# A change to a kernel

A Trainium2 kernel in raw Bass. Each change is traced through the code before it is run; then its result is given, and at the end why.

## The inputs

The reference program's inputs, by name, type and shape:

~~~text
x: float32 [4, 512, 128]
ctx_1024: float32 [4, 77, 128]
mask_Bx1xSxS2_if1: int32 [4, 1, 512, 77]
mask_1x1xSxS2_if1: int32 [1, 1, 512, 77]
g_xattn: float32 [2]
g_ffn: float32 [2]
L0_xattn_Wq: float32 [128, 128]
L0_xattn_bq: float32 [128]
L0_xattn_Wk: float32 [128, 128]
L0_xattn_bk: float32 [128]
L0_xattn_Wv: float32 [128, 128]
L0_xattn_bv: float32 [128]
L0_xattn_Wo: float32 [128, 128]
L0_xattn_bo: float32 [128]
L0_ffn_gate_w: float32 [8, 128]
L0_ffn_up_w: float32 [8, 128, 128]
L0_ffn_up_b: float32 [8, 128]
L0_ffn_down_w: float32 [8, 128, 128]
L0_ffn_down_b: float32 [8, 128]
L0_ffn_sh_up_w: float32 [128, 128]
L0_ffn_sh_up_b: float32 [128]
L0_ffn_sh_down_w: float32 [128, 128]
L0_ffn_sh_down_b: float32 [128]
L1_xattn_w_q: float32 [128, 128]
L1_xattn_w_k: float32 [128, 128]
L1_xattn_w_v: float32 [128, 128]
L1_xattn_w_o: float32 [128, 128]
L1_ffn_ln1_weight: float32 [128]
L1_ffn_ln1_bias: float32 [128]
L1_ffn_ln2_weight: float32 [128]
L1_ffn_ln2_bias: float32 [128]
L1_ffn_qkv_weight: float32 [256, 128]
L1_ffn_proj_weight: float32 [128, 128]
L1_ffn_router_weight: float32 [128, 8]
L1_ffn_moe_w1: float32 [8, 128, 512]
L1_ffn_moe_w2: float32 [8, 512, 128]
~~~

## The kernel

This version passes the check below. Parts that the changes do not touch are left out, as marked.

~~~python
import concourse.bass as bass
from concourse import mybir
from contextlib import ExitStack
B, S, D, P = 4, 512, 128, 128
TPB = S // P
NT = B * TPB
H, DK, KEYS = 16, 8, 77
HK = H * KEYS
HG = 4
NKC = 3
CR = -(-4 * KEYS // NKC)
CSTART = [0, CR, 4 * KEYS - CR]
NCH = HG * NKC
GROUPS = [(0, 6), (6, 6), (12, 4)]
NA = 2 * B
E = 8
CAP = -(-(B * S * 2 * 5) // (E * 4))
XT_TILES = CAP // P
FC = 4
KV = 8
BANK = 512
SCALE = float(DK) ** -0.5
FAR = float(4 * E * CAP)
def shape_constants():
    import numpy as np
    p = np.arange(P)
    d = np.arange(D)
    vmask = np.zeros((P, NKC, D))
    for i, c0 in enumerate(CSTART):
        new = p + c0 >= (CSTART[i - 1] + CR if i else 0)
        vmask[:, i, :] = ((p[:, None] + c0) // KEYS == d // DK % 4) & new[:, None] & (p < CR)[:, None]
    parts = {
        "ident": np.eye(P),
        "hmask": (p[:, None] // DK == np.arange(H)) * SCALE,
        "vmask": vmask.reshape(P, NKC * D),
        "dest": 2 * (P * np.arange(NT)[None, :, None] + p[:, None, None]) + np.arange(2),
        "iota": np.broadcast_to(np.arange(E), (P, E)),
        "before": p[:, None] < p,
        "ones": np.ones((P, P)),
    }
    at, start = {}, 0
    parts["dest"] = parts["dest"].reshape(P, 2 * NT)
    for k, a in parts.items():
        at[k] = (start, start + a.shape[1])
        start += a.shape[1]
    return np.ascontiguousarray(np.concatenate(list(parts.values()), 1).astype(np.float32)), at
def gated_layers_kernel(nc, x, ctx_t, mask_b, mask_1, consts, at, sq, gate, up_w, down_w, cols, rows_b,
                        down_rows, gates, qkv_t, router, moe_w1, moe_w2, out):
    f32, bf16, i32, u32 = mybir.dt.float32, mybir.dt.bfloat16, mybir.dt.int32, mybir.dt.uint32
    ALU, ACT, AX = mybir.AluOpType, mybir.ActivationFunctionType, mybir.AxisListType
    ds = bass.ds
    SLOTS = range(B + 7)
    NU = E + 1
    def chunks_of(k, p):
        tau, j = divmod(3 * TPB * k + p - 4, 3)
        if tau < 0 or tau >= TPB * NA or p in (4, 5):
            return []
        return [(tau, i) for i in ((0, 1, 2) if p == 6 else (j,))]
    U0 = 3
    def mix(k):
        return k - 2 if 0 <= k - 2 < B else None
    def inner(k):
        return k - 6 if 0 <= k - 6 < B else None
    def tail(k):
        return k - 7 if 0 <= k - 7 < B else None
    def done(k):
        return k - 1 if 1 <= k <= NA else None
    def coming(k):
        return k + 1 if k + 1 < NA else None
    TAKER = dict(flipA="A", flipM="A", proj="V", gate="V", flipQ="A", prep="V", qkva="A", qkvb="A", flipX="A",
                 flipC="A", router="V", flipP="A", rank="V", out="V", q="A")
    def places(k):
        at = dict(flipA=0, flipM=0, proj=1, gate=1, flipQ=2, prep=3, qkva=3, qkvb=4, flipX=4, flipC=5, router=5,
                  flipP=6, rank=6, out=8, q=9,
                  num=4, den=5, zstats=0, xq=1, hidden=1, xl=2, attended=6, iscores=6, iexp=7, rin=5, rout=7, resid=8,
                  ivals=9, norm=10)
        if k == NA:
            at.update(qkvb=6, flipX=7, out=7, router=8, rank=9, iscores=7, iexp=8, rin=9, rout=10, ivals=9, resid=7, norm=8)
        if k == NA + 1:
            at.update(flipX=5, router=6, rank=7, iscores=5, iexp=5, rin=6, ivals=7, rout=8)
        return at
    uses = ["prep0", "flipP0", "q0"]
    slot_of = dict.fromkeys(uses, 0)
    for k in SLOTS:
        batch = dict(flipA=tail(k), flipM=mix(k), proj=tail(k), gate=mix(k), flipQ=inner(k), prep=coming(k), qkva=inner(k),
                     qkvb=inner(k), flipX=tail(k), flipC=mix(k), router=tail(k), flipP=coming(k), out=done(k), rank=tail(k),
                     q=coming(k))
        for n in sorted((n for n in batch if batch[n] is not None), key=lambda n: places(k)[n]):
            uses.append(f"{n}{batch[n]}")
            slot_of[uses[-1]] = k
    M, BANK_OF, TAKEN, BEFORE = {}, {}, {}, {}
    taken, last = {"A": 0, "V": 0}, {}
    for i, use in enumerate(uses):
        ring = 1 if mix(slot_of[use]) is not None else 2 if slot_of[use] < 2 else 3
        bank, taker = i % ring, TAKER[use.rstrip("0123456789")]
        taken[taker] += 1
        M[use], BANK_OF[use], TAKEN[use], BEFORE[use] = i, bank, (taker, taken[taker]), last.get(bank)
        last[bank] = use
    FIRST_Y = [u for u in uses if BANK_OF[u] == 2][0]
    U_BEFORE = [u for u in uses if BANK_OF[u] == 1 and slot_of[u] < 2][-1]
    ctx = ExitStack()
    with ctx:
        def sb(name, shape, dt=f32):
            return ctx.enter_context(nc.sbuf_tensor(name, shape, dt))
        def sem(name):
            return ctx.enter_context(nc.semaphore(name))
        slot_x = nc.dram_tensor("slot_x", [E * CAP, D + 1], f32, kind="Internal").ap()
        token_y = nc.dram_tensor("token_y", [2 * NT * P, D], f32, kind="Internal").ap()
        X = sb("X", [P, NT, D])
        Z = sb("Z", [P, NT, D])
        QKV = sb("QKV", [P, B, TPB * KV, 4 * DK])
        XL = sb("XL", [P, 2, NT, D + 1])
        CST = sb("CST", [P, consts.shape[1]])
        SQ = sb("SQ", [P, 10, D])
        GATE = sb("GATE", [P, E])
        RT = sb("RT", [P, E])
        UPW = sb("UPW", [P, NU, P])
        DNW = sb("DNW", [P, E, D])
        QKVT = sb("QKVT", [P, 2 * D])
        COLS = sb("COLS", [P, cols.shape[1]])
        ROWS = sb("ROWS", [P, 2, D])
        DB = sb("DB", [E + 1, D])
        TG = sb("TG", [P, 4])
        CTX = sb("CTX", [P, B, KEYS])
        CTX4 = sb("CTX4", [P, B, 4, KEYS])
        KT = sb("KT", [P, KEYS])
        KEXP = sb("KEXP", [P, 2, HK])
        BVM = sb("BVM", [P, NKC, D])
        VX = sb("VX", [P, 3, NKC, D])
        MZB = sb("MZB", [P, NT, KEYS], i32)
        MZ1 = sb("MZ1", [P, TPB, KEYS], i32)
        ANY = sb("ANY", [P, 2])
        ANYI = sb("ANYI", [1, 2], i32)
        NEG = sb("NEG", [P, 2])
        HALF = sb("HALF", [P, TPB])
        BEFB = sb("BEFB", [P, P], bf16)
        ONEB = sb("ONEB", [P, P], bf16)
        ST = sb("ST", [P, 2, TPB, 6])
        MV = sb("MV", [P, 2, TPB, 2])
        VE = sb("VE", [P, 2, TPB])
        RS = sb("RS", [P, 2, TPB])
        XP = sb("XP", [P, TPB, D])
        XM = sb("XM", [P, TPB, D])
        XQ = sb("XQ", [P, TPB, D])
        FP = sb("FP", [P, S])
        FM = sb("FM", [P, S])
        FQ = sb("FQ", [P, S])
        FA = sb("FA", [P, S])
        FR = sb("FR", [P, S])
        OF = sb("OF", [P, S])
        QT = sb("QT", [P, 2, S])
        MX = sb("MX", [P, H])
        PR = sb("PR", [P, 3, HK])
        PT = sb("PT", [P, NCH, S])
        RD = sb("RD", [P, S])
        XR = sb("XR", [P, TPB, D])
        GBO = sb("GBO", [P, D])
        LG = sb("LG", [P, NT, E])
        M8 = sb("M8", [P, NT, E])
        I8 = sb("I8", [P, NT, E], u32)
        IF = sb("IF", [P, NT, 2])
        OH = sb("OH", [P, 2, NT, E])
        LM = sb("LM", [P, TPB, E])
        EX = sb("EX", [P, TPB, E])
        CM = sb("CM", [P, TPB, E + 1])
        CW = sb("CW", [P, TPB, E])
        DN = sb("DN", [P, TPB])
        RC = sb("RC", [P, TPB])
        CMT = sb("CMT", [E + 1, S])
        SL = sb("SL", [P, 2, S])
        YA = sb("YA", [P, TPB, D])
        AO = sb("AO", [P, TPB, D])
        PRD = sb("PRD", [P, B, S])
        XE = sb("XE", [P, 2, XT_TILES, D + 1])
        DEST = sb("DEST", [P, 2, XT_TILES], u32)
        W1 = sb("W1", [P, 2, FC * P])
        W2 = sb("W2", [P, 2, FC, D])
        SC = sb("SC", [P, B, TPB * H])
        SM = sb("SM", [P, TPB * H])
        SR = sb("SR", [P, TPB * H])
        CB = sb("CB", [P, 2 * NT, E], bf16)
        RK = sb("RK", [P, NT, E])
        TK = sb("TK", [P, 2, TPB, E])
        SLT = sb("SLT", [P, 3, 2, TPB])
        KEEP = sb("KEEP", [P, 2, NT])
        DNW1 = sb("DNW1", [P, NT])
        WT = sb("WT", [P, 2, NT])
        SCI = sb("SCI", [P, NT, 2], u32)
        SPARE = sb("SPARE", [P, 4])
        ZERO = sb("ZERO", [P, D + 1])
        pt_flat = PT[:, :, :].rearrange("p a k -> p (a k)")
        GT = [pt_flat[:, i * FC * CAP:(i + 1) * FC * CAP].rearrange("p (f n) -> p f n", f=FC) for i in range(2)]
        XT = KEXP[:, :, :].rearrange("p a k -> p (a k)")[:, 0:2 * CAP].rearrange("p (i n) -> p i n", i=2)
        YS = PRD[:, :, :].rearrange("p t k -> p (t k)")[:, 0:2 * CAP].rearrange("p (i c d) -> p i c d", i=2, d=D)
        GA = QKV[:, :, :, :].rearrange("p s n d -> p (s n d)").rearrange("p (t k d) -> p t k d", t=NT, k=2)
        def const(name, rows=P):
            return CST[0:rows, at[name][0]:at[name][1]]
        ident = const("ident")
        vmask = const("vmask").rearrange("p (i d) -> p i d", i=NKC)
        col = {n: COLS[:, i:i + 1] for i, n in enumerate(
            ["bq0", "bk0", "zero", "ln1w", "ln1b", "ln2w", "ln2b"] + [f"up{e}" for e in range(NU)])}
        S0, S1, T_, NUM, DEN, U_, Y_, M_ = [ctx.enter_context(nc.psum_tensor(n, [P, BANK], f32))
                                            for n in ("S0", "S1", "T", "NUM", "DEN", "U", "Y", "M")]
        SBK = [S0, S1]
        def sems(text):
            return [sem(n) for n in text.split()]
        small_loaded, masks_loaded, att_loaded, x_loaded, rest_loaded, ffn_loaded, w_loaded0, w_loaded1 = sems(
            "small_loaded masks_loaded att_loaded x_loaded rest_loaded ffn_loaded w_loaded0 w_loaded1")
# ... lines 209 to 212 left out
        kt_ready, kexp_ready, vx_ready, xr_ready, dve_done, var_ready, rstd_ready = sems(
            "kt_ready kexp_ready vx_ready xr_ready dve_done var_ready rstd_ready")
        xp_ready, xm_ready, xq_ready, xl_ready, xl2_ready, m_ready, act_took, dve_took = sems("xp_ready xm_ready xq_ready xl_ready xl2_ready m_ready act_took dve_took")
        scores_ready, scores_taken, probs_ready, ptrans_ready, pt_ready, pv_ready, o_ready = sems(
            "scores_ready scores_taken probs_ready ptrans_ready pt_ready pv_ready o_ready")
        x_updated, z_ready, exp_in, exp_out, comb_ready, up_ready, silu_ready, down_ready, y_taken = sems(
            "x_updated z_ready exp_in exp_out comb_ready up_ready silu_ready down_ready y_taken")
        in_scores, in_exp, ao_ready, top_in, top_exp, cb_ready, slots_ready, scattered = sems(
            "in_scores in_exp ao_ready top_in top_exp cb_ready slots_ready scattered")
        xe_loaded0, xe_loaded1, xe_flipped, xt_ready, eup_ready, gelu_ready, edown_ready, ye_ready, dests_ready = sems(
            "xe_loaded0 xe_loaded1 xe_flipped xt_ready eup_ready gelu_ready edown_ready ye_ready dests_ready")
# ... lines 224 to 227 left out
        xe_loaded, w_loaded = [xe_loaded0, xe_loaded1], [w_loaded0, w_loaded1]
        def headed(ap, n):
            return ap.rearrange("p (h k) -> p h k", h=n)
        def xs(b):
            return X[:, b * TPB:(b + 1) * TPB, :].rearrange("p t d -> p (t d)")
        def bank(use):
            return [M_, U_, Y_][BANK_OF[use]]
        def took(eng, use):
            taker, n = TAKEN[use]
            eng.wait_ge(act_took if taker == "A" else dve_took, n)
        def wait(eng, semaphore, value):
            if value > 0:
                eng.wait_ge(semaphore, value)
        block = ctx.enter_context(nc.Block())
        @block.sync
        def _(sp):
# ... lines 244 to 257 left out
            sp.dma_start(QKVT[:, :], qkv_t).then_inc(ffn_loaded, 16)
            sp.dma_start(RT[:, :], router).then_inc(ffn_loaded, 16)
            sp.wait_ge(zero_ready, 1)
            sp.dma_start(slot_x.rearrange("(p q) d -> p q d", p=P),
                         ZERO[:, :].unsqueeze(1).broadcast_to([P, E * CAP // P, D + 1])).then_inc(slots_blank, 16)
            half_y = token_y.rearrange("(i p q) d -> i p q d", i=2, p=P)
            for i in range(2):
                sp.dma_start(half_y[i], ZERO[:, 0:D].unsqueeze(1).broadcast_to([P, NT, D])).then_inc(y_blank, 16)
            for i in range(2):
                sp.dma_start(W1[:, i, :], moe_w1[:, i]).then_inc(w_loaded[i], 16)
                sp.dma_start(W2[:, i, :, :], moe_w2[:, i]).then_inc(w_loaded[i], 16)
            sp.wait_ge(scattered, 16 * 2 * NT)
            slots = slot_x.rearrange("(e c p) d -> p e c d", c=XT_TILES, p=P)
            for i in range(2):
                sp.dma_start(XE[:, i, :, :], slots[:, i]).then_inc(xe_loaded[i], 16)
            with sp.Fori(0, E // 2 - 1) as pair:
                for i in range(2):
                    nxt = ds(pair * 2 + (2 + i), 1)
                    sp.wait_ge(xe_flipped, pair * 2 + (i + 1))
                    sp.wait_ge(dests_ready, pair * 2 + (i + 1))
                    sp.dma_start(XE[:, i:i + 1, :, :], slots[:, nxt]).then_inc(xe_loaded[i], 16)
                    sp.wait_ge(edown_ready, pair * 2 + (i + 1))
                    sp.dma_start(W1[:, i:i + 1, :], moe_w1[:, nxt]).then_inc(w_loaded[i], 16)
                    sp.dma_start(W2[:, i:i + 1, :, :], moe_w2[:, nxt]).then_inc(w_loaded[i], 16)
            for i in range(2):
                sp.wait_ge(y_out[i], 16 * XT_TILES * (E // 2))
            for s in range(B):
                sp.dma_start(GA[:, s * TPB:(s + 1) * TPB, :, :],
                             token_y[2 * s * S:2 * (s + 1) * S, :].rearrange("(t p j) d -> p t j d", p=P, j=2)).then_inc(gathered[s], 16)
            for s in range(B):
                sp.wait_ge(final_ready, s + 1)
                sp.dma_start(out[s * S:(s + 1) * S, :].rearrange("(t p) d -> p t d", p=P),
                             X[:, s * TPB:(s + 1) * TPB, :]).then_inc(out_stored, 16)
            sp.wait_ge(out_stored, 16 * B)
        @block.gpsimd
        def _(pool):
            nc.gpsimd.memset(HALF[:, :], -0.5)
            nc.gpsimd.memset(NEG[:, 0:1], -60000.0)
            nc.gpsimd.memset(NEG[:, 1:2], -1e9)
            nc.gpsimd.memset(CM[:, :, E:E + 1], 1.0)
            nc.gpsimd.memset(CB[:, 0:NT, :], 0.0)
            nc.gpsimd.memset(ZERO[:, D:D + 1], FAR)
            nc.gpsimd.memset(ZERO[:, 0:D], 0.0).then_inc(zero_ready, 1)
            norms = [0]
            def rstd():
                n = norms[0]
                norms[0] += 1
                pool.wait_ge(var_ready, n + 1)
                nc.gpsimd.tensor_tensor(RS[:, n % 2, :], VE[:, n % 2, :], HALF[:, :], ALU.pow).then_inc(rstd_ready, 1)
            def keys(k):
                pool.wait_ge(kt_ready, k + 1)
                wait(pool, scores_ready, 3 * TPB * (k - 1))
                nc.gpsimd.tensor_tensor(headed(KEXP[:, k % 2, :], H), KT[:, :].unsqueeze(1).broadcast_to([P, H, KEYS]),
                                        const("hmask").unsqueeze(2).broadcast_to([P, H, KEYS]), ALU.mult).then_inc(kexp_ready, 1)
            pool.wait_ge(zero_ready, 1)
            rstd()
            pool.wait_ge(small_loaded, 16 * 5)
            nc.gpsimd.tensor_copy(CTX4[:, :, :, :], CTX[:, :, :].unsqueeze(2).broadcast_to([P, B, 4, KEYS])).then_inc(ctx4_ready, 1)
            for i in range(NKC):
                ins = nc.gpsimd.tensor_tensor(BVM[:, i, :], vmask[:, i, :], ROWS[:, 1, :], ALU.mult)
            ins.then_inc(consts_ready, 1)
            keys(0)
            pool.wait_ge(masks_loaded, 32)
            nc.gpsimd.tensor_scalar(MZB[:, :, :], MZB[:, :, :], 0.0, None, ALU.is_equal)
            nc.gpsimd.tensor_scalar(MZ1[:, :, :], MZ1[:, :, :], 0.0, None, ALU.is_equal).then_inc(maskz_ready, 1)
            pool.wait_ge(tanh_ready, 1)
            nc.gpsimd.tensor_scalar(GBO[:, :], ROWS[:, 0, :], TG[:, 0:1], None, ALU.mult).then_inc(gbo_ready, 1)
            nc.gpsimd.tensor_copy(BEFB[:, :], const("before"))
            nc.gpsimd.tensor_copy(ONEB[:, :], const("ones")).then_inc(pool_ready, 1)
            for j in range(2):
                ins = nc.gpsimd.tensor_copy(XL[:, j, :, D], const("dest").rearrange("p (t j) -> p t j", j=2)[:, :, j])
            ins.then_inc(dest_ready, 1)
            pool.wait_ge(dest_ready, 1)
            pool.wait_ge(slots_blank, 16)
            pool.wait_ge(gbo_ready, 1)
            pool.wait_ge(x_loaded, 16)
            pool.wait_ge(rest_loaded, 16)
            for k in SLOTS:
                if inner(k) is not None:
                    rstd()
                if tail(k) is not None:
                    rstd()
                if coming(k) is not None:
                    rstd()
                    keys(k + 1)
                if 1 <= k <= B:
                    b = k - 1
                    if b:
                        took(pool, f"out{b - 1}")
                    nc.gpsimd.tensor_tensor(XR[:, :, :], X[:, b * TPB:(b + 1) * TPB, :],
                                            GBO[:, :].unsqueeze(1).broadcast_to([P, TPB, D]), ALU.add).then_inc(xr_ready, 1)
                if done(k) is not None:
                    rstd()
                if tail(k) is not None:
                    T = slice(tail(k) * TPB, (tail(k) + 1) * TPB)
                    pool.wait_ge(xl_ready, tail(k) + 1)
                    nc.gpsimd.tensor_copy(XL[:, 1, T, 0:D], XL[:, 0, T, 0:D]).then_inc(xl2_ready, 1)
                    pool.wait_ge(xl2_ready, tail(k) + 1)
                    pool.wait_ge(slots_ready, tail(k) + 1)
                    for T in range(tail(k) * TPB, (tail(k) + 1) * TPB):
                        for j in range(2):
                            nc.gpsimd.indirect_dma_start(
                                out=slot_x, out_offset=bass.IndirectOffsetOnAxis(ap=SCI[:, T, j:j + 1], axis=0),
                                in_=XL[:, j, T, :], in_offset=None, bounds_check=E * CAP - 1, oob_is_err=False).then_inc(scattered, 16)
            def passed(c):
                return nc.gpsimd.tensor_tensor(SPARE[:, c:c + 1], HALF[:, 0:1], HALF[:, 0:1], ALU.mult)
            pool.wait_ge(y_blank, 32)
            nc.gpsimd.memset(SPARE[:, :], 0.0).then_inc(ys_free, 2)
            pool.wait_ge(ys_free, 2)
            with pool.Fori(0, E // 2) as pair:
                for i in range(2):
                    pool.wait_ge(xe_loaded[i], pair * 16 + 16)
                    passed(0)
                    nc.gpsimd.tensor_copy(DEST[:, i, :], XE[:, i, :, D]).then_inc(dests_ready, 1)
                    pool.wait_ge(dests_ready, pair * 2 + (i + 1))
                    passed(1)
                    pool.wait_ge(ye_ready, pair * 2 + (i + 2))
                    passed(2)
                    for c in range(XT_TILES):
                        nc.gpsimd.indirect_dma_start(
                            out=token_y, out_offset=bass.IndirectOffsetOnAxis(ap=DEST[:, i, c:c + 1], axis=0),
                            in_=YS[:, i, c, :], in_offset=None, bounds_check=2 * NT * P - 1, oob_is_err=False).then_inc(y_out[i], 16)
                    pool.wait_ge(y_out[i], pair * (16 * XT_TILES) + 16 * XT_TILES)
                    passed(3).then_inc(ys_free, 1)
        @block.scalar
        def _(act):
            act.wait_ge(small_loaded, 16 * 5)
            nc.scalar.activation(TG[:, :], TG[:, :], ACT.Tanh).then_inc(tanh_ready, 1)
            def m_out(use, dst, bias=None, scale=1.0, rows=P):
                act.wait_ge(m_ready, M[use] + 1)
                if bias is None:
                    nc.scalar.activation(dst, bank(use)[0:rows, :], ACT.Copy).then_inc(act_took, 1)
                else:
                    nc.scalar.activation(dst, bank(use)[0:rows, :], ACT.Identity, bias=bias, scale=scale).then_inc(act_took, 1)
            def queries(k):
                wait(act, scores_ready, 3 * TPB * (k - 1))
                m_out(f"q{k}", QT[:, k % 2, :], bias=col["bq0" if k < B else "zero"])
            def chunk(tau, j):
                k, t = tau // TPB, tau % TPB
                wait(act, pv_ready, k)
                act.wait_ge(ptrans_ready, 3 * tau + j + 1)
                nc.scalar.activation(PT[0:CR, 4 * j:4 * j + 4, t * P:(t + 1) * P],
                                     T_[0:CR, :].rearrange("p (c n) -> p c n", c=4), ACT.Copy).then_inc(pt_ready, 1)
            def silu(b, e):
                n = NU * b + e
                act.wait_ge(up_ready, n + 1)
                wait(act, down_ready, n - 1)
                nc.scalar.activation(SL[:, n % 2, :], U_[:, :], ACT.Silu, bias=col[f"up{e}"]).then_inc(silu_ready, 1)
            m_out("flipP0", FP[:, :])
            queries(0)
            for k in SLOTS:
                mb, ib, tb, nb = mix(k), inner(k), tail(k), coming(k)
                at = places(k)
                for p in range(3 * TPB):
                    tau = TPB * k + p // 3
                    if p == at["flipA"] and tb is not None:
                        m_out(f"flipA{tb}", FA[:, :])
# ... lines 415 to 418 left out
                    if p == at["qkva"] and ib is not None:
                        m_out(f"qkva{ib}", QKV[:, ib, 0:2 * KV, :].rearrange("p n d -> p (n d)"))
                    if p == at["qkvb"] and ib is not None:
                        m_out(f"qkvb{ib}", QKV[:, ib, 2 * KV:4 * KV, :].rearrange("p n d -> p (n d)"))
                    if p == at["flipX"] and tb is not None:
                        m_out(f"flipX{tb}", FR[:, :], bias=col["ln2b"], scale=col["ln2w"])
                    if p == at["flipC"] and mb is not None:
                        m_out(f"flipC{mb}", CMT[:, :], rows=E + 1)
# ... lines 427 to 434 left out
                    if p == at["gate"] and mb is not None:
                        act.wait_ge(exp_in, mb + 1)
                        nc.scalar.activation(EX[:, :, :], EX[:, :, :], ACT.Exp).then_inc(exp_out, 1)
                    if p == at["iexp"] and ib is not None:
                        act.wait_ge(in_scores, ib + 1)
                        nc.scalar.activation(SC[:, 0:ib + 1, :], SC[:, 0:ib + 1, :], ACT.Exp, scale=SCALE).then_inc(in_exp, 1)
                    if p % 3 == 2 and tau < TPB * NA:
                        act.wait_ge(scores_taken, 3 * (tau + 1))
                        nc.scalar.activation(PR[:, tau % 3, :], PR[:, tau % 3, :], ACT.Exp).then_inc(probs_ready, 1)
            act.wait_ge(top_in, 1)
            nc.scalar.activation(WT[:, 1, :], WT[:, 1, :], ACT.Exp).then_inc(top_exp, 1)
            half = CAP // 2
            with act.Fori(0, E // 2) as pair:
                for i in range(2):
# ... lines 449 to 453 left out
        def _(dve):
            links = [0]
            def link(ins):
                links[0] += 1
                ins.then_inc(dve_done, 1)
                dve.wait_ge(dve_done, links[0])
            norms = [0]
            def stats(src):
                n = norms[0] % 2
                for t in range(TPB):
                    ins = nc.vector.bn_stats(ST[:, n, t, :], src(t))
                link(ins)
                for t in range(TPB):
                    ins = nc.vector.bn_aggr(MV[:, n, t, :], ST[:, n, t, :])
                link(ins)
                nc.vector.tensor_scalar(VE[:, n, :], MV[:, n, :, 1], 1e-5, None, ALU.add).then_inc(var_ready, 1)
            def apply(src, dst, done):
                n = norms[0] % 2
                norms[0] += 1
                dve.wait_ge(rstd_ready, norms[0])
                for t in range(TPB):
                    ins = nc.vector.tensor_scalar(dst(t), src(t), MV[:, n, t, 0:1], RS[:, n, t:t + 1], ALU.subtract, ALU.mult)
                ins.then_inc(done, 1)
            def tile_of(buf, b):
                return lambda t: buf[:, b * TPB + t, :]
            def prep(k):
                dve.wait_ge(m_ready, M[f"prep{k}"] + 1)
                wait(dve, kexp_ready, k)
                nc.vector.tensor_scalar(KT[:, :], bank(f"prep{k}")[:, 0:KEYS], col["bk0" if k < B else "zero"], None, ALU.add).then_inc(kt_ready, 1)
                v = VX[0:CR, k % 3, :, :].rearrange("p i d -> p (i d)")
                wait(dve, pv_ready, k - 2)
                ins = nc.vector.tensor_tensor(v, bank(f"prep{k}")[0:CR, P:P + NKC * D], const("vmask", CR), ALU.mult)
                ins.then_inc(dve_took, 1)
                if k < B:
                    took(dve, f"prep{k}")
                    nc.vector.tensor_tensor(v, v, BVM[0:CR, :, :].rearrange("p i d -> p (i d)"), ALU.add).then_inc(vx_ready, 1)
            def groups(tau, g, hidden):
                l, mz = (0, MZB[:, tau, :]) if tau < NT else (1, MZ1[:, tau % TPB, :])
                h0, n = GROUPS[g]
                v = 3 * tau + g
                sc = headed(SBK[v % 2][:, 0:n * KEYS], n)
                dve.wait_ge(scores_ready, v + 1)
                with dve.If_ne(hidden, 0):
                    nc.vector.copy_predicated(sc, mz.unsqueeze(1).broadcast_to([P, n, KEYS]),
                                              NEG[:, l:l + 1].unsqueeze(2).broadcast_to([P, n, KEYS])).then_inc([hidden0, hidden1][l], 1)
                    dve.wait_ge([hidden0, hidden1][l], v % (3 * NT) + 1)
                link(nc.vector.reduce_max(MX[:, h0:h0 + n], sc, AX.X))
                if g == 0:
                    wait(dve, ptrans_ready, 3 * (tau - 2))
                nc.vector.tensor_tensor(headed(PR[:, tau % 3, h0 * KEYS:(h0 + n) * KEYS], n), sc,
                                        MX[:, h0:h0 + n].unsqueeze(2).broadcast_to([P, n, KEYS]),
                                        ALU.subtract).then_inc(scores_taken, 1)
            def attended(k):
                dve.wait_ge(pv_ready, k + 1)
                link(nc.vector.reciprocal(RD[:, :], DEN[:, :]))
                wait(dve, m_ready, M[f"out{k - 1}"] + 1 if k else 0)
                nc.vector.tensor_tensor(OF[:, :], NUM[:, :], RD[:, :], ALU.mult).then_inc(o_ready, 1)
            def residual(k):
                l, b = k // B, k % B
                dve.wait_ge(m_ready, M[f"out{k}"] + 1)
                if l == 0:
                    dve.wait_ge(xr_ready, b + 1)
                rest = XR[:, :, :].rearrange("p t d -> p (t d)") if l == 0 else xs(b)
                nc.vector.scalar_tensor_tensor(out=xs(b), in0=bank(f"out{k}")[:, :], scalar=TG[:, 2 * l:2 * l + 1], in1=rest,
                                               op0=ALU.mult, op1=ALU.add).then_inc(dve_took, 1)
                took(dve, f"out{k}")
            def top2(lg, T0, n):
                for T in range(n):
                    ins = nc.vector.max_index(I8[:, T0 + T, :], M8[:, T0 + T, :], lg[:, T, :])
                link(ins)
                link(nc.vector.tensor_copy(IF[:, T0:T0 + n, :], I8[:, T0:T0 + n, 0:2]))
                for j in range(2):
                    ins = nc.vector.tensor_tensor(OH[:, j, T0:T0 + n, :], const("iota").unsqueeze(1).broadcast_to([P, n, E]),
                                                  IF[:, T0:T0 + n, j:j + 1].broadcast_to([P, n, E]), ALU.is_equal)
                link(ins)
            def gating_in(b):
                dve.wait_ge(m_ready, M[f"gate{b}"] + 1)
                nc.vector.tensor_copy(LM[:, :, :].rearrange("p t e -> p (t e)"), bank(f"gate{b}")[:, 0:TPB * E]).then_inc(dve_took, 1)
                took(dve, f"gate{b}")
                for t in range(TPB):
                    ins = nc.vector.max(M8[:, t, :], LM[:, t, :])
                link(ins)
                nc.vector.tensor_tensor(EX[:, :, :], LM[:, :, :], M8[:, 0:TPB, 0:1].broadcast_to([P, TPB, E]),
                                        ALU.subtract).then_inc(exp_in, 1)
            def gating_out(b):
                dve.wait_ge(exp_out, b + 1)
                link(nc.vector.tensor_tensor(CW[:, :, :], EX[:, :, :], OH[:, 0, 0:TPB, :], ALU.mult))
                link(nc.vector.reduce_sum(DN[:, :], CW[:, :, :], AX.X))
                link(nc.vector.tensor_scalar(DN[:, :], DN[:, :], 1e-20, None, ALU.add))
                link(nc.vector.reciprocal(RC[:, :], DN[:, :]))
                nc.vector.tensor_tensor(CM[:, :, 0:E], CW[:, :, :], RC[:, :].unsqueeze(2).broadcast_to([P, TPB, E]), ALU.mult).then_inc(comb_ready, 1)
                dve.wait_ge(comb_ready, b + 1)
            def unit(b, e):
# ... lines 547 to 550 left out
                if e == E:
                    ins = nc.vector.tensor_tensor(ya, Y_[:, :], ya, ALU.add)
                for t in range(TPB if e < E else 0):
                    y, w = Y_[:, t * P:(t + 1) * P], CM[:, t, e:e + 1]
                    if e == 0:
                        ins = nc.vector.tensor_scalar(YA[:, t, :], y, w, None, ALU.mult)
                    else:
                        ins = nc.vector.scalar_tensor_tensor(out=YA[:, t, :], in0=y, scalar=w, in1=YA[:, t, :], op0=ALU.mult, op1=ALU.add)
                ins.then_inc(y_taken, 1)
            def mixed(b):
                dve.wait_ge(y_taken, NU * (b + 1))
                nc.vector.scalar_tensor_tensor(out=xs(b), in0=YA[:, :, :].rearrange("p t d -> p (t d)"), scalar=TG[:, 1:2],
                                               in1=xs(b), op0=ALU.mult, op1=ALU.add).then_inc(x_updated, 1)
                dve.wait_ge(x_updated, b + 1)
            def by_head(ap):
                return ap.rearrange("p (n j d) -> p n j d", j=2, d=DK)
            def kv_of(t, which):
                return QKV[:, t, :, (2 + which) * DK:(3 + which) * DK].unsqueeze(2).broadcast_to([P, TPB * KV, 2, DK])
            def inner_scores(s):
                took(dve, f"qkvb{s}")
                q = QKV[:, s, :, 0:2 * DK].rearrange("p n (j d) -> p n j d", j=2)
                for t in range(s + 1):
                    ins = nc.vector.tensor_tensor(by_head(PRD[:, t, :]), q, kv_of(t, 0), ALU.mult)
                link(ins)
                link(nc.vector.reduce_sum(SC[:, 0:s + 1, :], PRD[:, 0:s + 1, :].rearrange("p t (n d) -> p t n d", d=DK), AX.X))
                link(nc.vector.reduce_max(SM[:, :], SC[:, 0:s + 1, :].rearrange("p t n -> p n t"), AX.X))
                nc.vector.tensor_tensor(SC[:, 0:s + 1, :], SC[:, 0:s + 1, :], SM[:, :].unsqueeze(1).broadcast_to([P, s + 1, TPB * H]),
                                        ALU.subtract).then_inc(in_scores, 1)
            def inner_values(s):
# ... lines 580 to 586 left out
                for t in range(s + 1):
                    dst = ao if t == 0 else PRD[:, t, :]
                    w = SC[:, t, :].rearrange("p (n j) -> p n j", j=2).unsqueeze(3).broadcast_to([P, TPB * KV, 2, DK])
                    ins = nc.vector.tensor_tensor(by_head(dst), w, kv_of(t, 1), ALU.mult)
# ... lines 591 to 595 left out
            def routing_in(b):
                T0 = b * TPB
                dve.wait_ge(m_ready, M[f"router{b}"] + 1)
                nc.vector.tensor_copy(LG[:, T0:T0 + TPB, :].rearrange("p t e -> p (t e)"), bank(f"router{b}")[:, 0:TPB * E]).then_inc(dve_took, 1)
                took(dve, f"router{b}")
                for T in range(T0, T0 + TPB):
                    ins = nc.vector.max(M8[:, T, :], LG[:, T, :])
                link(ins)
                top2(LG[:, T0:T0 + TPB, :], T0, TPB)
                nc.vector.tensor_tensor(CB[:, NT + T0:NT + T0 + TPB, :], OH[:, 0, T0:T0 + TPB, :], OH[:, 1, T0:T0 + TPB, :],
                                        ALU.add).then_inc(cb_ready, 1)
            def routing_out(b):
                T = slice(b * TPB, (b + 1) * TPB)
                rank, slot, far = (SLT[:, i, :, :] for i in range(3))
                dve.wait_ge(m_ready, M[f"rank{b}"] + 1)
                nc.vector.tensor_copy(RK[:, T, :].rearrange("p t e -> p (t e)"), bank(f"rank{b}")[:, 0:TPB * E]).then_inc(dve_took, 1)
                took(dve, f"rank{b}")
                link(nc.vector.tensor_tensor(TK[:, :, :, :], RK[:, T, :].unsqueeze(1).broadcast_to([P, 2, TPB, E]), OH[:, :, T, :], ALU.mult))
                link(nc.vector.reduce_sum(rank, TK[:, :, :, :], AX.X))
                link(nc.vector.tensor_scalar(KEEP[:, :, T], rank, float(CAP), None, ALU.is_lt))
                nc.vector.scalar_tensor_tensor(out=slot, in0=IF[:, T, :].rearrange("p t j -> p j t"), scalar=float(CAP), in1=rank,
                                               op0=ALU.mult, op1=ALU.add)
                link(nc.vector.tensor_scalar(far, KEEP[:, :, T], -FAR, FAR, ALU.mult, ALU.add))
                nc.vector.tensor_tensor(SCI[:, T, :].rearrange("p t j -> p j t"), far, slot, ALU.add).then_inc(slots_ready, 1)
            def flipped(use):
                if use in M:
                    dve.wait_ge(m_ready, M[use] + 1)
# ... lines 623 to 633 left out
            dve.wait_ge(anyint_ready, 1)
            hidden = [dve.alloc_register(f"hidden{l}") for l in range(2)]
            for l in range(2):
                dve.reg_load(hidden[l], ANYI[0:1, l:l + 1])
            dve.wait_ge(rest_loaded, 16)
            for k in SLOTS:
                mb, ib, tb, ab, nb = mix(k), inner(k), tail(k), done(k), coming(k)
                at = places(k)
                for p in range(3 * TPB):
                    if mb is not None and p > U0:
                        unit(mb, p - 1 - U0)
                    if k < NA:
                        groups(TPB * k + p // 3, p % 3, hidden[k // B])
                    if p == at["zstats"] and ib is not None:
                        stats(tile_of(Z, ib))
                    if p == at["xq"] and ib is not None:
                        flipped(f"flipQ{ib - 1}")
                        apply(tile_of(Z, ib), lambda t: XQ[:, t, :], xq_ready)
                    if p == at["hidden"] and tb is not None:
                        zs = Z[:, tb * TPB:(tb + 1) * TPB, :].rearrange("p t d -> p (t d)")
                        dve.wait_ge(m_ready, M[f"proj{tb}"] + 1)
                        nc.vector.tensor_tensor(zs, bank(f"proj{tb}")[:, :], zs, ALU.add).then_inc(dve_took, 1)
                        took(dve, f"proj{tb}")
                        stats(tile_of(Z, tb))
                    if p == at["gate"] and mb is not None:
                        gating_in(mb)
                    if p == at["gate"] + 1 and mb is not None:
                        top2(LM, 0, TPB)
                        link(nc.vector.tensor_tensor(OH[:, 0, 0:TPB, :], OH[:, 0, 0:TPB, :], OH[:, 1, 0:TPB, :], ALU.add))
                    if p == at["xl"] and tb is not None:
                        if tb == 0:
                            dve.wait_ge(dest_ready, 1)
                        apply(tile_of(Z, tb), lambda t: XL[:, 0, tb * TPB + t, 0:D], xl_ready)
                    if p == at["prep"] - 1 and nb is not None:
                        stats(tile_of(X, nb % B))
                    if p == at["gate"] + 2 and mb is not None:
                        gating_out(mb)
                    if p == at["prep"] and nb is not None:
                        prep(nb)
                        flipped(f"flipP{k}")
                        apply(tile_of(X, nb % B), lambda t: XP[:, t, :], xp_ready)
                    if p == at["rin"] and tb is not None:
                        routing_in(tb)
                    if p == at["attended"] and ab is not None:
                        attended(ab)
                    if p == at["iscores"] and ib is not None:
                        inner_scores(ib)
                    if p == at["rout"] and tb is not None:
                        routing_out(tb)
                    if p == at["resid"] and ab is not None:
                        residual(ab)
                        stats(tile_of(X, ab % B))
                    if p == at["ivals"] and ib is not None:
                        inner_values(ib)
                    if p == at["norm"] and ab is not None:
                        b = ab % B
                        if ab < B:
                            flipped(f"flipM{b - 1}")
                            apply(tile_of(X, b), lambda t: XM[:, t, :], xm_ready)
                        else:
                            apply(tile_of(X, b), tile_of(Z, b), z_ready)
                            dve.wait_ge(z_ready, b + 1)
# ... lines 696 to 710 left out
            def inputs(i, flips):
                dve.wait_ge(xe_flipped, flips)
                nc.vector.tensor_scalar(XT[:, i, 0:BANK], S0[:, :], col["ln2w"], col["ln2b"], ALU.mult, ALU.add)
                nc.vector.tensor_scalar(XT[:, i, BANK:CAP], S1[:, 0:CAP - BANK], col["ln2w"], col["ln2b"],
                                        ALU.mult, ALU.add).then_inc(xt_ready, 1)
            def outputs(i, downs):
                dve.wait_ge(edown_ready, downs)
                dve.wait_ge(ys_free, downs)
                ys = YS[:, i, :, :].rearrange("p c d -> p (c d)")
                nc.vector.tensor_copy(ys[:, 0:BANK], Y_[:, :])
                nc.vector.tensor_copy(ys[:, BANK:CAP], NUM[:, 0:CAP - BANK]).then_inc(ye_ready, 1)
            inputs(0, 1)
            with dve.Fori(0, E // 2 - 1) as pair:
# ... lines 724 to 739 left out
        def _(pe):
            mm = nc.tensor.matmul
            def free(use):
                if BEFORE[use] is not None:
                    took(pe, BEFORE[use])
                if use == FIRST_Y:
                    pe.wait_ge(y_taken, NU * B)
                if BEFORE[use] == U_BEFORE:
                    pe.wait_ge(silu_ready, NU * B)
            def flip(use, src, src_ready, value):
                pe.wait_ge(src_ready, value)
                free(use)
                for t in range(TPB):
                    tile = src(t)
                    ins = nc.tensor.transpose(bank(use)[0:tile.shape[1], t * P:(t + 1) * P], tile, ident)
                ins.then_inc(m_ready, 1)
            def project(use, src, w, width=D, tiles=range(TPB)):
                free(use)
                for i, t in enumerate(tiles):
                    ins = mm(bank(use)[:, i * width:(i + 1) * width], src[:, t * P:(t + 1) * P], w, start=True, stop=True)
                ins.then_inc(m_ready, 1)
            def prep(k):
                l, b = k // B, k % B
                free(f"prep{k}")
                mm(bank(f"prep{k}")[:, 0:KEYS], SQ[:, 4 * l + 1, :], CTX[:, b, :], start=True, stop=True)
                if k == 0:
                    pe.wait_ge(ctx4_ready, 1)
                ctx4 = CTX4[:, b, :, :].rearrange("p h k -> p (h k)")
                for i, c0 in enumerate(CSTART):
                    ins = mm(bank(f"prep{k}")[0:CR, P + i * D:P + (i + 1) * D], ctx4[:, c0:c0 + CR],
                             SQ[:, 4 * l + 2, :], start=True, stop=True)
                ins.then_inc(m_ready, 1)
            def queries(k):
                took(pe, f"flipP{k}")
                free(f"q{k}")
                mm(bank(f"q{k}")[:, :], SQ[:, 4 * (k // B), :], FP[:, :], start=True, stop=True).then_inc(m_ready, 1)
            def scores(tau, g):
                k, t = tau // TPB, tau % TPB
                h0, n = GROUPS[g]
                v = 3 * tau + g
                if t == 0 and g == 0:
                    pe.wait_ge(kexp_ready, k + 1)
                    took(pe, f"q{k}")
                wait(pe, scores_taken, v - 1)
                mm(SBK[v % 2][:, 0:n * KEYS], QT[:, k % 2, t * P:(t + 1) * P], KEXP[:, k % 2, h0 * KEYS:(h0 + n) * KEYS],
                   start=True, stop=True).then_inc(scores_ready, 1)
            def chunks(tau, j):
                w = 3 * tau + j
                if j == 0:
                    pe.wait_ge(probs_ready, tau + 1)
                wait(pe, pt_ready, w)
                for c in range(4 * j, 4 * j + 4):
                    c0 = c // NKC * 4 * KEYS + CSTART[c % NKC]
                    ins = nc.tensor.transpose(T_[0:CR, (c % 4) * P:(c % 4 + 1) * P],
                                              PR[:, tau % 3, c0:c0 + CR], ident)
                ins.then_inc(ptrans_ready, 1)
            def values(k, bank):
                if bank is NUM:
                    pe.wait_ge(pt_ready, 3 * TPB * (k + 1))
                    if k < B:
                        pe.wait_ge(vx_ready, k + 1)
                    else:
                        took(pe, f"prep{k}")
                    wait(pe, o_ready, k)
                for i in range(NKC):
                    for hg in range(HG):
                        w = VX[0:CR, k % 3, i, 32 * hg:32 * hg + 32] if bank is NUM else vmask[0:CR, i, 0:32]
                        ins = mm(bank[32 * hg:32 * hg + 32, :], w, PT[0:CR, hg * NKC + i, :],
                                 start=(i == 0), stop=(i == NKC - 1), tile_position=(0, 32 * hg))
                if bank is DEN:
                    ins.then_inc(pv_ready, 1)
            def ranks(b):
                pe.wait_ge(cb_ready, b + 1)
                if b == 0:
                    pe.wait_ge(pool_ready, 1)
                free(f"rank{b}")
                cb = CB[:, :, :].rearrange("p t e -> p (t e)")
                c0, n = (NT + b * TPB) * E, TPB * E
                mm(bank(f"rank{b}")[:, 0:n], BEFB[:, :], cb[:, c0:c0 + n], start=True, stop=False)
                last = (b + 1) * TPB - 1
                for j in range(1, last + 1):
                    ins = mm(bank(f"rank{b}")[:, 0:n], ONEB[:, :], cb[:, c0 - j * E:c0 - j * E + n], start=False, stop=(j == last))
                ins.then_inc(m_ready, 1)
            def up(b, e):
                n = NU * b + e
                wait(pe, silu_ready, n)
                if n == 0:
                    took(pe, U_BEFORE)
                mm(U_[:, :], UPW[:, e, :], FM[:, :], start=True, stop=True).then_inc(up_ready, 1)
            def down(b, e):
                n = NU * b + e
                pe.wait_ge(silu_ready, n + 1)
                wait(pe, y_taken, n)
                h, w = SL[:, n % 2, :], (SQ[:, 9, :] if e == E else DNW[:, e, :])
                for t in range(TPB):
                    ins = mm(Y_[:, t * P:(t + 1) * P], h[:, t * P:(t + 1) * P], w, start=True, stop=(e < E))
                    if e == E:
                        ins = mm(Y_[:, t * P:(t + 1) * P], CMT[:, t * P:(t + 1) * P], DB[:, :], start=False, stop=True)
                ins.then_inc(down_ready, 1)
            pe.wait_ge(small_loaded, 16 * 5)
# ... lines 840 to 847 left out
            for k in SLOTS:
                mb, ib, tb, ab, nb = mix(k), inner(k), tail(k), done(k), coming(k)
                at = places(k)
                for p in range(3 * TPB):
# ... lines 852 to 854 left out
                    if p == at["flipM"] and mb is not None:
                        flip(f"flipM{mb}", lambda t: XM[:, t, :], xm_ready, mb + 1)
                    if p == at["proj"] and tb is not None:
                        took(pe, f"flipA{tb}")
                        project(f"proj{tb}", FA, SQ[:, 8, :])
                    if p == at["gate"] and mb is not None:
                        took(pe, f"flipM{mb}")
# ... lines 862 to 866 left out
                    if p == at["qkva"] and ib is not None:
                        took(pe, f"flipQ{ib}")
                        project(f"qkva{ib}", FQ, QKVT[:, :], width=2 * D, tiles=(0, 1))
                    if p == at["qkvb"] and ib is not None:
                        project(f"qkvb{ib}", FQ, QKVT[:, :], width=2 * D, tiles=(2, 3))
                    if p == at["flipX"] and tb is not None:
# ... lines 873 to 901 left out
            def flips(i, loads, e):
                pe.wait_ge(xe_loaded[i], loads * 16)
                pe.wait_ge(xt_ready, e)
                for c in range(XT_TILES):
                    ins = nc.tensor.transpose(SBK[c // 4][:, (c % 4) * P:(c % 4 + 1) * P], XE[:, i, c, 0:D], ident)
                ins.then_inc(xe_flipped, 1)
            def hidden(i, loads, e, gelus):
                pe.wait_ge(w_loaded[i], loads * 32)
                pe.wait_ge(xt_ready, e + 1)
                for q in range(2 * FC):
                    if gelus is not None or q > 3:
                        pe.wait_ge(gelu_ready, (gelus if gelus is not None else 0) + (q - 3))
                    mm([T_, DEN, U_, M_][q % 4][:, 0:half], W1[:, i, (q // 2) * P:(q // 2 + 1) * P],
                       XT[:, i, (q % 2) * half:(q % 2 + 1) * half], start=True, stop=True).then_inc(eup_ready, 1)
            def output(i, e, gelus):
                pe.wait_ge(gelu_ready, gelus)
                pe.wait_ge(ye_ready, e + 1)
                for c in range(XT_TILES):
                    dst = Y_[:, c * P:(c + 1) * P] if c < 4 else NUM[:, 0:P]
                    for f in range(FC):
                        ins = mm(dst, GT[i][:, f, c * P:(c + 1) * P], W2[:, i, f, :], start=(f == 0), stop=(f == FC - 1))
                ins.then_inc(edown_ready, 1)
# ... lines 924 to 938 left out
def kernel(**inputs):
# ... lines 940 to 945 left out
    consts, at = shape_constants()
# ... lines 947 to 973 left out
    args = {n: nc.dram_tensor(n, v.shape, mybir.dt.from_np(v.dtype), kind="ExternalInput").ap() for n, v in arrays.items()}
    out = nc.dram_tensor("out", (B * S, D), mybir.dt.float32, kind="ExternalOutput").ap()
    gated_layers_kernel(nc, at=at, out=out, **args)
# ... lines 977 to 979 left out
~~~

## The check

Each version is built for the chip and then run in the instruction-level simulator with its race detector on. The run must end, and the outputs must be finite and agree with the reference within bounds. A version can fail by a data race, a semaphore race, a deadlock, NaN or inf, wrong values, a read of memory that it has not written, or a refusal by the build. The simulator fills memory that was never written with NaN and refuses most reads of bytes that still belong to an earlier tile.

## Change 1, to the kernel above

~~~diff
--- before.py
+++ after.py
@@ -52,10 +52,12 @@
     SLOTS = range(B + 7)
     NU = E + 1
     def chunks_of(k, p):
+        if k == NA:
+            return [(TPB * NA - 2, 2)] + [(TPB * NA - 1, j) for j in range(3)] if p == 0 else []
         tau, j = divmod(3 * TPB * k + p - 4, 3)
-        if tau < 0 or tau >= TPB * NA or p in (4, 5):
+        if tau < 0 or tau >= TPB * NA or p == 4:
             return []
-        return [(tau, i) for i in ((0, 1, 2) if p == 6 else (j,))]
+        return [(tau, i) for i in {5: (0,), 6: (1, 2)}.get(p, (j,))]
     U0 = 3
     def mix(k):
         return k - 2 if 0 <= k - 2 < B else None
@@ -75,7 +77,8 @@
                   num=4, den=5, zstats=0, xq=1, hidden=1, xl=2, attended=6, iscores=6, iexp=7, rin=5, rout=7, resid=8,
                   ivals=9, norm=10)
         if k == NA:
-            at.update(qkvb=6, flipX=7, out=7, router=8, rank=9, iscores=7, iexp=8, rin=9, rout=10, ivals=9, resid=7, norm=8)
+            at.update(num=1, den=2, proj=2, hidden=3, attended=4, qkvb=3, out=5, xl=5, iscores=5, resid=6, iexp=6, flipX=6,
+                      norm=7, router=7, rank=8, rin=8, ivals=9, rout=9)
         if k == NA + 1:
             at.update(flipX=5, router=6, rank=7, iscores=5, iexp=5, rin=6, ivals=7, rout=8)
         return at
@@ -309,6 +312,17 @@
                 wait(pool, scores_ready, 3 * TPB * (k - 1))
                 nc.gpsimd.tensor_tensor(headed(KEXP[:, k % 2, :], H), KT[:, :].unsqueeze(1).broadcast_to([P, H, KEYS]),
                                         const("hmask").unsqueeze(2).broadcast_to([P, H, KEYS]), ALU.mult).then_inc(kexp_ready, 1)
+            def scatter(b):
+                T = slice(b * TPB, (b + 1) * TPB)
+                pool.wait_ge(xl_ready, b + 1)
+                nc.gpsimd.tensor_copy(XL[:, 1, T, 0:D], XL[:, 0, T, 0:D]).then_inc(xl2_ready, 1)
+                pool.wait_ge(xl2_ready, b + 1)
+                pool.wait_ge(slots_ready, b + 1)
+                for T in range(b * TPB, (b + 1) * TPB):
+                    for j in range(2):
+                        nc.gpsimd.indirect_dma_start(
+                            out=slot_x, out_offset=bass.IndirectOffsetOnAxis(ap=SCI[:, T, j:j + 1], axis=0),
+                            in_=XL[:, j, T, :], in_offset=None, bounds_check=E * CAP - 1, oob_is_err=False).then_inc(scattered, 16)
             pool.wait_ge(zero_ready, 1)
             rstd()
             pool.wait_ge(small_loaded, 16 * 5)
@@ -337,6 +351,8 @@
                     rstd()
                 if tail(k) is not None:
                     rstd()
+                if tail(k - 1) is not None:
+                    scatter(tail(k - 1))
                 if coming(k) is not None:
                     rstd()
                     keys(k + 1)
@@ -348,17 +364,7 @@
                                             GBO[:, :].unsqueeze(1).broadcast_to([P, TPB, D]), ALU.add).then_inc(xr_ready, 1)
                 if done(k) is not None:
                     rstd()
-                if tail(k) is not None:
-                    T = slice(tail(k) * TPB, (tail(k) + 1) * TPB)
-                    pool.wait_ge(xl_ready, tail(k) + 1)
-                    nc.gpsimd.tensor_copy(XL[:, 1, T, 0:D], XL[:, 0, T, 0:D]).then_inc(xl2_ready, 1)
-                    pool.wait_ge(xl2_ready, tail(k) + 1)
-                    pool.wait_ge(slots_ready, tail(k) + 1)
-                    for T in range(tail(k) * TPB, (tail(k) + 1) * TPB):
-                        for j in range(2):
-                            nc.gpsimd.indirect_dma_start(
-                                out=slot_x, out_offset=bass.IndirectOffsetOnAxis(ap=SCI[:, T, j:j + 1], axis=0),
-                                in_=XL[:, j, T, :], in_offset=None, bounds_check=E * CAP - 1, oob_is_err=False).then_inc(scattered, 16)
+            scatter(B - 1)
             def passed(c):
                 return nc.gpsimd.tensor_tensor(SPARE[:, c:c + 1], HALF[:, 0:1], HALF[:, 0:1], ALU.mult)
             pool.wait_ge(y_blank, 32)
~~~

### Trace

1. Hunks in order.
 - `chunks_of`: the old p=6 burst of three becomes one chunk at p=5 and two at p=6. At k=NA=8 the last four chunks all go to p=0. It touches T_, PR, PT, ptrans_ready and pt_ready.
 - `places(8)`: new positions for num, den, proj, hidden, attended, qkvb, out, xl, iscores, resid, iexp, flipX, norm, router, rank, rin and rout. It touches M_, U_, Y_, NUM, DEN, m_ready, act_took and dve_took.
 - Pool: a function `scatter(b)` replaces the inline block. It is called one slot later, plus `scatter(B - 1)` after the loop. It touches XL, SCI, slot_x, xl2_ready and scattered.

2. Does every chunk still occur once and in order? With 12k+p-4, slot 0 gives p=5: (0,0); p=6: (0,1),(0,2); p=7: divmod(3,3) = (1,0). Middle, k=3: p=3 gives 35 → (11,2), p=4 none, p=5 (12,0), p=6 (12,1),(12,2), p=7 (13,0). Slot 7, p=11 gives 91 → (30,1). Slot 8, p=0 gives (30,2),(31,0),(31,1),(31,2). Slots 9 and 10 give tau ≥ 34, hence nothing. The total is 96 in order, so `3 * tau + j + 1` stays true to the count.

3. Can chunk (4k,0) at p=5 overwrite PT that values(k-1) still reads? ACT has `wait(act, pv_ready, k)`, incremented by the last DEN matmul. NUM precedes DEN on PE, and the Trainium skill's tensor-engine page states that matmuls start and complete in program order. The overwrite is closed.

4. Can that earlier wait lock ACT? DEN of k-1 is placed at p=5. PE's chunk (4k,0) needs `pt_ready` 12k, from ACT's chunk at p=3, and `probs_ready` 4k+1, from the exp at p=2. It does not need its own ACT copy; only (4k,1) at p=6 does. So DEN is reachable whichever side of the chunk it stands on. For p=5 in mix slots, flipC on ACT is printed ahead of the omitted lines. The exact order of chunk, silu, down and DEN is left out. DVE's `unit(mb, p - 1 - U0)` takes unit 1 at p=5, but the positions of silu and down are not printed.

5. Slot 8, p=0: PE chunk (31,0) needs pt_ready 93, that is ACT's chunk(30,2), and ACT executes `m_out(f"flipA{tb}")` first. Would PE put chunks before flipA? The PE lines before flipM, three of them, are left out. ACT's first item and the proj code's position after the gap fit flipA standing there; the chunk call itself is unseen. Given flipA first, the four chunks alternate PE, ACT, PE, ACT on T_ through `pt_ready >= w`. probs_ready 32 comes from ACT slot 7, p=11. ACT needs pv_ready 7, given in slot 7.

6. NUM(7) at p=1 needs pt_ready 96, met by ACT p=0, and o_ready 7, met by attended(6) in slot 7. prep7 was taken in slot 6. DEN(7) at p=2 gives pv_ready 8. DVE attended(7) at p=4 waits for it and for `M[out6]+1`, so OF is not overwritten under out6. PE out7 is at p=5, with residual(7) at p=6.

7. Do the PE emission order and the `uses` order agree in slot 8? The sort gives flipA1(0), proj1(2), flipQ2(2), qkva2(3), qkvb2(3), out7(5), flipX1(6), router1(7), rank1(8). Ties follow batch order: proj before flipQ and qkva before qkvb. The printed PE code has proj ahead of the gap holding flipQ, and qkva ahead of qkvb. ACT takes flipA, flipQ, qkva, qkvb, flipX; its code has that order at p=3. DVE takes proj at p=3, out at p=6, router at p=8 and rank at p=9, again in order. All counts match.

8. Bank reuse, ring 3, with i for flipA1:
 - qkva (i+3) waits for flipA taken.
 - qkvb (i+4) waits for proj taken by DVE `hidden` at p=3, which needs only the earlier proj matmuls.
 - out7 waits for flipQ, flipX for qkva, and router for qkvb, all ACT work at p≤3.
 - rank (i+8) waits for out7, taken at p=6.
 - In slot 9 flipA2 waits for flipX1, proj2 for router1 and flipQ3 for rank1, taken at p=9.
 The graph points backwards everywhere. Nine uses remain in the slot, and FIRST_Y and U_BEFORE, both set in earlier slots, do not move.

9. `stats` and `apply` must alternate, because only apply advances `norms`. Slot 8 on DVE: zstats 0, xq 1; hidden 3, xl 5; resid 6, norm 7. They alternate, and Pool's rstd calls are inner, tail, done, the same sequence. Slot 9 keeps zstats 0, xq 1, hidden 1, xl 2, with xq before hidden in code.

10. Other moved consumers. flipX at p=6 follows xl at p=5. Router at p=7 takes FR from ACT p=6, and FR's former reader router0 precedes flipX1 on PE. rin at p=8 gives cb_ready 2 for rank at p=8, then rout is at p=9. iscores at p=5 waits `took qkvb2`; iexp at p=6 waits in_scores; ivals is at p=9, after. ACT at p=6 handles flipX before iexp, and DVE's xl precedes iscores, so no loop arises. inner_values is partly left out, but flipA1 at p=0 is far ahead of the AO rewrite at p=9.

11. Pool. `tail(k - 1)` is 0, 1, 2 for k = 8, 9, 10, and the tail call gives 3. That makes 4·4·2 = 32 DMAs, 512 on `scattered`, what SP awaits (16·2·16). xl2_ready runs 1..4. Slot 8's scatter(0) needs xl_ready 1 and slots_ready 1 from slot 7. The rstds that DVE's slot 7 needs are issued before it. Does delay expose XL or SCI to overwriting? Both are indexed by tile T over NT, so batch b+1 uses other columns. Data reads are guarded by xl_ready, xl2_ready, slots_ready and the earlier dest_ready.

12. Weighing: counts, bank order, norm pairing and scatter totals all hold. The riskiest new access is PT written from p=5 while values may still be reading, closed by `wait(act, pv_ready, k)`. The remaining doubt is a deadlock through omitted PE/ACT ordering at p=0 of slot 8 or p=5. The forecast is that the version passes.

Verdict before the run: it passes the check (chance of passing: 87 in 100).

### Result

The version passed the check.

## Why change 1 passed

A near version deadlocked:

~~~text
DeadlockException: Deadlock detected!
simulate(): machine quiescent with 43 timeline(s) still parked — deadlock:
  core 0 I-234: parked on SemWait { wait: SyncWait { sync_type: semaphore, id: 127, ant_name: Some("var_ready"), wait_mode: sem_ge_imm, wait_value: Some(20), wait_reg: None }, receive_overhead_ns: 35 }
  core 0 I-2905: parked on SemWait { wait: SyncWait { sync_type: semaphore, id: 134, ant_name: Some("m_ready"), wait_mode: sem_ge_imm, wait_value: Some(56), wait_reg: None }, receive_overhead_ns: 7 }
[cut]
~~~

From that version to this one:

~~~diff
--- before.py
+++ after.py
@@ -54,5 +54,5 @@
     def chunks_of(k, p):
         if k == NA:
-            return [(TPB * NA - 1, j) for j in range(3)] if p == 0 else []
+            return [(TPB * NA - 2, 2)] + [(TPB * NA - 1, j) for j in range(3)] if p == 0 else []
         tau, j = divmod(3 * TPB * k + p - 4, 3)
         if tau < 0 or tau >= TPB * NA or p == 4:
~~~

The easiest place to break is the hand-off of the last chunks into slot 8. By `divmod(3 * TPB * k + p - 4, 3)`, slot 7 at p=11 gives 91, which is chunk (30,1). The new `k == NA` branch replaces the formula, so it must itself supply (30,2) as well as (31,0), (31,1) and (31,2). It does, so every chunk from 0 to 95 occurs once and in order.

The counts depend on that. `chunks(31, 0)` has w = 93 and executes `wait(pe, pt_ready, w)`, while ACT waits for `ptrans_ready` 3·31+0+1 = 94. The near version lists only the three chunks of tau 31. Then `pt_ready` stops at 92 and `ptrans_ready` at 92, so PE and ACT both park at (31,0).

The message fits. Counting `uses` gives M["proj1"] = 55, so `m_ready` 56 is likely DVE's wait for proj1, which PE never issues. Without it `hidden` never runs `stats`, and Pool's second `rstd` of slot 8, its twentieth, is parked on `var_ready` 20. The PE and ACT waits are in the cut part. The deciding rule, that each chunk must be listed once because the waits are absolute counts, comes from the code.

On a chip. No chip run of this version is shown, and a pass in the simulator leaves that open.

The trace in hindsight. The forecast was right. Step 2 decided it: 91 → (30,1) at slot 7, p=11, then (30,2) and the three chunks of tau 31, in all 96. Step 5 names the very wait the near version misses, `pt_ready` 93. Steps 4 and 5 rested on left-out lines, the PE and ACT order around chunks, DEN and flipA; step 10 leaned on the partly left out inner_values. The pass settles the deadlock doubt of step 12 for the simulator. The order of the left-out lines themselves stays unseen.

To carry over. When a special case replaces an index formula for the last slot of a software pipeline, list what the formula still owed at the boundary and check that absolute semaphore counts such as `3 * tau + j + 1` are all reached.
